# A change to a kernel

A Trainium2 kernel in Tile for eight cores. Each change is traced through the code before it is run; then its result is given, and at the end why.

## The inputs

From the reference program:

~~~python
kernel_name = 'mk_vit_tower_d1_tok_img1024_r4_64fd41'
~~~

The reference program's inputs, by name, type and shape, before any split over the cores:

~~~text
x: bfloat16 [4, 5, 128, 128]
L0_tok_W: bfloat16 [320, 256]
L0_tok_gamma: bfloat16 [256]
L0_attn_ln_w: bfloat16 [256]
L0_attn_ln_b: bfloat16 [256]
L0_attn_W_qkv: bfloat16 [256, 768]
L0_attn_b_qkv: bfloat16 [768]
L0_attn_W_proj: bfloat16 [256, 256]
L0_attn_b_proj: bfloat16 [256]
L0_ffn_router_w: bfloat16 [256, 8]
L0_ffn_w_in: bfloat16 [8, 256, 256]
L0_ffn_b_in: bfloat16 [8, 256]
L0_ffn_w_out: bfloat16 [8, 256, 256]
L0_ffn_b_out: bfloat16 [8, 256]
~~~

## The kernel

This version passes the check below. Lines that stand in the diff are not repeated here, as marked.

~~~python
from concourse import bass, mybir
F32 = mybir.dt.float32
BF = mybir.dt.bfloat16
FP = mybir.dt.float16
# ... lines 5 to 324 stand in the diff
~~~

## The check

Each version is built for the chip and then run in the instruction-level simulator with its race detector on. The run must end, and the outputs must be finite and agree with the reference within bounds. A version can fail by a data race, a semaphore race, a deadlock, NaN or inf, wrong values, a read of memory that it has not written, or a refusal by the build. The simulator fills memory that was never written with NaN and refuses most reads of bytes that still belong to an earlier tile. Tile gives a tile its slot at its first write; tiles of one tag take their slots in the order in which the code first writes them, while other ready work may be reordered; a deadlock over slots is found when the kernel is built. The race detector takes semaphore waits and drains, with what follows from them, as order. Queue order serves between TensorE's matmuls and transposes, except in the row-tile case below; on another engine it does not order a compute instruction's write after an earlier compute instruction's read, whatever the distance. It also counts as data races, when nothing orders them, two engines on one PSUM bank and 32-partition quadrant, reads included; two matmuls from different row tiles of one tiling mode into one bank and quadrant; and two Pool instructions in which different Q7 cores both read or both write the same 16 partitions, the cores being counted from each operand's start partition. A wait on an engine's compute instruction covers its earlier compute instructions. Most reads of SBUF or PSUM bytes last written under another tensor's name are refused, padding included.

## Change 1, to the kernel above

~~~diff
--- before.py
+++ after.py
@@ -5,320 +5,345 @@
 ALU = mybir.AluOpType
 ACTF = mybir.ActivationFunctionType
 AX = mybir.AxisListType
+ET = mybir.EngineType
 EPS = 1e-5
 SHIFT = 40.0
+N = 256
 def input_shard_spec():
     return {"x": (("core_a", "core_b"), None, None, None)}
 def kernel(tc, ins, outs):
     nc = tc.nc
     V, S, G, T = nc.vector, nc.scalar, nc.gpsimd, nc.tensor
     out = outs[0]
-    pid = nc.partition_id(engines=[mybir.EngineType.PE])
-    own = pid % 2
     with (
         tc.sbuf_pool(name="sb", bufs=1) as sb,
         tc.psum_pool(name="pm", bufs=4) as pm,
         tc.psum_pool(name="ps", bufs=2) as ps,
     ):
-        def pt(shape, dt=F32):
-            return pm.tile(shape, dt, tag="m", name="pmt")
-        S.preload_act_table_set("natural_log_exp_and_others")
-        xt = sb.tile([40, 16, 128], BF, name="xt")
-        for c in range(5):
-            eng = nc.sync if c % 2 == 0 else nc.scalar
-            eng.dma_start(out=xt[8 * c:8 * c + 8], in_=ins["x"][0, c].rearrange("(h p) w -> p h w", p=8))
-        Wt = sb.tile([40, 8, 256], BF, name="Wt")
-        nc.scalar.dma_start(out=Wt[:], in_=ins["L0_tok_W"][:, :].rearrange("(f q) d -> f q d", q=8))
-        vecs = sb.tile([8, 128], BF, name="vecs")
-        gbc = sb.tile([128, 256], BF, name="gbc")
-        nc.sync.dma_start(out=vecs[0:2], in_=ins["L0_tok_gamma"][:].rearrange("(a b) -> a b", b=128))
-        nc.sync.dma_start(out=vecs[2:4], in_=ins["L0_attn_ln_w"][:].rearrange("(a b) -> a b", b=128))
-        nc.sync.dma_start(out=vecs[4:6], in_=ins["L0_attn_ln_b"][:].rearrange("(a b) -> a b", b=128))
-        nc.sync.dma_start(out=vecs[6:8], in_=ins["L0_attn_b_qkv"][512:768].rearrange("(a b) -> a b", b=128))
-        wqkv = sb.tile([128, 2, 768], BF, name="wqkv")
-        nc.sync.dma_start(out=wqkv[:], in_=ins["L0_attn_W_qkv"][:, :].rearrange("(c p) n -> p c n", p=128))
-        bqrow = sb.tile([1, 256], BF, name="bqrow")
-        nc.scalar.dma_start(out=bqrow[:], in_=ins["L0_attn_b_qkv"][0:256].rearrange("(a b) -> a b", a=1))
-        wp = sb.tile([128, 2, 256], BF, name="wp")
-        nc.sync.dma_start(out=wp[:], in_=ins["L0_attn_W_proj"][:, :].rearrange("(c p) n -> p c n", p=128))
-        bprow = sb.tile([1, 256], BF, name="bprow")
-        nc.scalar.dma_start(out=bprow[:], in_=ins["L0_attn_b_proj"][:].rearrange("(a b) -> a b", a=1))
-        rw = sb.tile([128, 2, 8], BF, name="rw")
-        nc.scalar.dma_start(out=rw[:], in_=ins["L0_ffn_router_w"][:, :].rearrange("(c p) n -> p c n", p=128))
-        bin16 = sb.tile([16, 128], BF, name="bin16")
-        nc.scalar.dma_start(out=bin16[:], in_=ins["L0_ffn_b_in"][:, :].rearrange("e (c n) -> (e c) n", n=128))
-        bout = sb.tile([8, 256], BF, name="bout")
-        nc.scalar.dma_start(out=bout[:], in_=ins["L0_ffn_b_out"][:, :])
-        win = sb.tile([128, 8, 2, 256], BF, name="win")
-        wout = sb.tile([128, 8, 2, 256], BF, name="wout")
-        for q in range(2):
-            es = slice(4 * q, 4 * q + 4)
-            for c in range(2):
-                nc.sync.dma_start(out=win[:, es, c, :], in_=ins["L0_ffn_w_in"][es, c * 128:(c + 1) * 128, :].rearrange("e p n -> p e n"))
-        for q in range(2):
-            es = slice(4 * q, 4 * q + 4)
-            for c in range(2):
-                nc.sync.dma_start(out=wout[:, es, c, :], in_=ins["L0_ffn_w_out"][es, c * 128:(c + 1) * 128, :].rearrange("e p n -> p e n"))
-        idF = sb.tile([128, 128], FP, name="idF")
-        V.memset(idF[:], 0.0)
-        G.affine_select(out=idF[:], in_=idF[:], pattern=[[-1, 128]], compare_op=ALU.not_equal, fill=1.0, base=0, channel_multiplier=1)
-        idB = sb.tile([128, 128], BF, name="idB")
-        V.tensor_copy(out=idB[:], in_=idF[:])
-        Cm = sb.tile([128, 2, 256], FP, name="Cm")
-        V.memset(Cm[:], -1.0 / 256)
-        for c in range(2):
-            G.affine_select(out=Cm[:, c, c * 128:(c + 1) * 128], in_=Cm[:, c, c * 128:(c + 1) * 128], pattern=[[-1, 128]],
-                            compare_op=ALU.not_equal, fill=255.0 / 256, base=0, channel_multiplier=1)
-        inv = sb.tile([128, 128], BF, name="inv")
-        V.memset(inv[:], 1.0 / 256)
-        inve = sb.tile([128, 128], BF, name="inve")
-        V.memset(inve[:], EPS * EPS / 256)
-        onerow = sb.tile([1, 128], FP, name="onerow")
-        V.memset(onerow[:], 1.0)
-        eb = sb.tile([128, 8], F32, name="eb")
-        V.memset(eb[:], 2.718281828459045)
-        mh = sb.tile([128, 8], F32, name="mh")
-        V.memset(mh[:], -0.5)
-        e3c = sb.tile([128, 1], F32, name="e3c")
-        V.memset(e3c[:], EPS ** 3)
-        shc = sb.tile([128, 1], F32, name="shc")
-        V.memset(shc[:], -SHIFT)
-        ind = sb.tile([16, 16, 128], BF, name="ind")
-        wq = sb.tile([128, 2, 16, 32], FP, name="wq")
-        wk = sb.tile([128, 2, 16, 32], FP, name="wk")
-        wv = sb.tile([128, 2, 256], FP, name="wv")
-        G.memset(wq[:], 0.0)
-        G.memset(wk[:], 0.0)
-        bq = sb.tile([1, 16, 32], FP, name="bq")
-        V.memset(bq[:], 0.0)
-        va = sb.tile([128, 2, 16, 17], BF, name="va")
-        G.memset(va[:, :, :, 16:17], 1.0)
-        vps = pt([128, 8], BF)
-        T.transpose(out=vps[:], in_=vecs[:], identity=idB[0:8, 0:8])
-        col = sb.tile([128, 8], F32, name="col")
-        V.tensor_copy(out=col[:], in_=vps[:])
-        lnb = sb.tile([128, 2], BF, name="lnb")
-        V.tensor_copy(out=lnb[:], in_=vps[:, 4:6])
-        GC = sb.tile([128, 2, 256], FP, name="GC")
-        for c in range(2):
-            V.tensor_scalar(out=GC[:, c, :], in0=Cm[:, c, :], scalar1=col[:, c:c + 1], scalar2=None, op0=ALU.mult)
-        CGC = sb.tile([128, 2, 256], FP, name="CGC")
-        CG = sb.tile([128, 2, 256], FP, name="CG")
-        pg = pt([128, 2, 256])
-        for c in range(2):
-            for k in range(2):
-                T.matmul(out=pg[:, c, :], lhsT=Cm[:, k, c * 128:(c + 1) * 128], rhs=GC[:, k, :], start=(k == 0), stop=(k == 1))
-        S.copy(out=CGC[:], in_=pg[:])
-        tb = sb.tile([128, 2, 2, 128], FP, name="tb")
-        xv = xt[:].rearrange("f h w -> f (h w)").rearrange("f (t s q) -> f q s t", s=2, q=8)
-        for d in range(2):
-            pT = pt([128, 2, 128])
-            for q in range(8):
-                T.matmul(out=pT[:], lhsT=Wt[:, q, d * 128:(d + 1) * 128], rhs=xv[:, q], start=(q == 0), stop=(q == 7))
-            if d == 0:
-                V.tensor_copy(out=tb[:, d], in_=pT[:])
-            else:
-                S.copy(out=tb[:, d], in_=pT[:])
-        for c in range(2):
-            lw = col[:, 2 + c:3 + c]
-            G.tensor_scalar(out=wk[:, c, :, 0:16], in0=wqkv[:, c, 256:512].rearrange("p (h e) -> p h e", e=16), scalar1=lw, scalar2=None, op0=ALU.mult)
-            G.tensor_scalar(out=wq[:, c, :, 0:16], in0=wqkv[:, c, 0:256].rearrange("p (h e) -> p h e", e=16), scalar1=lw, scalar2=None, op0=ALU.mult)
-            G.tensor_scalar(out=wv[:, c, :], in0=wqkv[:, c, 512:768], scalar1=lw, scalar2=None, op0=ALU.mult)
-        uc = sb.tile([128, 2, 2, 128], FP, name="uc")
-        sqU = sb.tile([128, 2, 2, 128], BF, name="sqU")
-        sqT = sb.tile([128, 2, 2, 128], BF, name="sqT")
-        for c in range(2):
-            pu = pt([128, 256])
-            for k in range(2):
-                T.matmul(out=pu[:], lhsT=CGC[:, k, c * 128:(c + 1) * 128], rhs=tb[:, k].rearrange("p a t -> p (a t)"), start=(k == 0), stop=(k == 1))
-            V.tensor_copy(out=uc[:, c].rearrange("p a t -> p (a t)"), in_=pu[:])
-            S.activation(out=sqU[:, c].rearrange("p a t -> p (a t)"), in_=pu[:], func=ACTF.Square, scale=float((1 + EPS) ** 0.5))
-        for c in range(2):
-            pu = pt([128, 256])
-            for k in range(2):
-                T.matmul(out=pu[:], lhsT=Cm[:, k, c * 128:(c + 1) * 128], rhs=tb[:, k].rearrange("p a t -> p (a t)"), start=(k == 0), stop=(k == 1))
-            S.activation(out=sqT[:, c].rearrange("p a t -> p (a t)"), in_=pu[:], func=ACTF.Square)
-        def ownsl(t, c):
-            return t[:, c, bass.ds(own, 1), :].rearrange("p a t -> p (a t)")
-        pb = pt([128, 128])
-        for n, (sq, w) in enumerate(((sqU, inv), (sqT, inve))):
-            for c in range(2):
-                T.matmul(out=pb[:], lhsT=w[:], rhs=ownsl(sq, c), start=(n == 0 and c == 0), stop=(n == 1 and c == 1))
-        s2bc = sb.tile([128, 128], F32, name="s2bc")
-        lnv = sb.tile([128, 128], F32, name="lnv")
-        S.activation(out=lnv[:], in_=pb[:], func=ACTF.Ln, bias=e3c[:])
-        S.activation(out=s2bc[:], in_=lnv[:], func=ACTF.Exp, scale=-0.5)
-        stdr = sb.tile([1, 128], FP, name="stdr")
-        S.activation(out=stdr[:], in_=lnv[0:1, :], func=ACTF.Exp, scale=0.5)
-        pc = pt([128, 4])
-        for half in range(2):
-            for n, (sq, w) in enumerate(((sqU, inv), (sqT, inve))):
-                for c in range(2):
-                    T.matmul(out=pc[:, half:half + 1], lhsT=sq[:, c, half, :], rhs=w[:, 0:1], start=(n == 0 and c == 0), stop=(n == 1 and c == 1))
-        for n, sq in enumerate((sqU, sqT)):
-            for c in range(2):
-                T.matmul(out=pc[:, 2 + n:3 + n], lhsT=ownsl(sq, c), rhs=inv[:, 0:1], start=(c == 0), stop=(c == 1))
-        s2c = sb.tile([128, 2], F32, name="s2c")
-        pcs = sb.tile([128, 4], F32, name="pcs")
-        V.tensor_scalar(out=pcs[:, 0:2], in0=pc[:, 0:2], scalar1=EPS ** 3, scalar2=None, op0=ALU.add)
-        V.tensor_scalar(out=pcs[:, 2:4], in0=pc[:, 2:4], scalar1=1.0, scalar2=None, op0=ALU.mult)
-        G.tensor_tensor(out=s2c[:], in0=pcs[:, 0:2], in1=mh[:, 0:2], op=ALU.pow)
-        ksc = sb.tile([128, 2], F32, name="ksc")
-        V.tensor_scalar(out=ksc[:], in0=s2c[:], scalar1=0.25, scalar2=None, op0=ALU.mult)
-        pq0 = pt([1, 256])
-        for c in range(2):
-            T.matmul(out=pq0[:], lhsT=lnb[:, c:c + 1], rhs=wqkv[:, c, 0:256], start=(c == 0), stop=(c == 1))
-        V.tensor_tensor(out=bq[:, :, 0:16], in0=pq0[:].rearrange("a (h e) -> a h e", e=16), in1=bqrow[:].rearrange("a (h e) -> a h e", e=16), op=ALU.add)
-        kT = sb.tile([128, 4, 256], FP, name="kT")
-        pk = ps.tile([128, 4, 256], F32, tag="s", name="pk")
-        for g in range(4):
-            for c in range(2):
-                T.matmul(out=pk[:, g, :], lhsT=wk[:, c, 4 * g:4 * g + 4, :].rearrange("p h e -> p (h e)"),
-                         rhs=uc[:, c].rearrange("p a t -> p (a t)"), start=(c == 0), stop=(c == 1))
-        S.copy(out=kT[:, 0:2], in_=pk[:, 0:2])
-        V.tensor_copy(out=kT[:, 2:4], in_=pk[:, 2:4])
-        qT = sb.tile([128, 4, 128], FP, name="qT")
-        pq = pt([128, 4, 128])
-        for g in range(4):
-            for c in range(2):
-                T.matmul(out=pq[:, g, :], lhsT=wq[:, c, 4 * g:4 * g + 4, :].rearrange("p h e -> p (h e)"), rhs=ownsl(uc, c), start=(c == 0), stop=False)
-            T.matmul(out=pq[:, g, :], lhsT=bq[:, 4 * g:4 * g + 4, :].rearrange("p h e -> p (h e)"), rhs=stdr[:], start=False, stop=True)
-        V.tensor_tensor(out=qT[:], in0=pq[:], in1=s2bc[:].unsqueeze(1).to_broadcast([128, 4, 128]), op=ALU.mult)
-        pv = pt([128, 2, 256])
-        for half in range(2):
-            for c in range(2):
-                T.matmul(out=pv[:, half, :], lhsT=uc[:, c, half, :], rhs=wv[:, c, :], start=(c == 0), stop=(c == 1))
-            S.activation(out=va[:, half, :, 0:16], in_=pv[:, half, :].rearrange("p (h e) -> p h e", e=16), func=ACTF.Identity, scale=s2c[:, half:half + 1])
-        P = sb.tile([128, 4, 2, 4, 128], BF, name="P")
-        o = sb.tile([128, 256], BF, name="o")
-        oT = sb.tile([128, 2, 128], BF, name="oT")
-        den = sb.tile([128, 16], F32, name="den")
-        for r in range(2):
-            st = [ps.tile([128, 2, 2, 2, 128], F32, tag="s", name="st") for _ in range(2)]
-            for kc in range(2):
-                for gg in range(2):
-                    g = 2 * r + gg
-                    for i in range(4):
-                        T.matmul(out=st[i // 2][:, i % 2, kc, gg, :], lhsT=kT[32 * i:32 * i + 32, g, kc * 128:(kc + 1) * 128],
-                                 rhs=qT[32 * i:32 * i + 32, g, :], start=True, stop=True)
-            for a in range(2):
-                for kc in range(2):
-                    S.activation(out=P[:, 2 * a:2 * a + 2, kc, 2 * r:2 * r + 2, :], in_=st[a][:, :, kc],
-                                 func=ACTF.Exp, scale=ksc[:, kc:kc + 1], bias=shc[:])
-            po = pt([128, 8, 17])
-            for i in range(4):
-                for gg in range(2):
-                    h = 4 * (2 * r + gg) + i
-                    for kc in range(2):
-                        T.matmul(out=po[:, 4 * gg + i, :], lhsT=P[:, i, kc, 2 * r + gg, :], rhs=va[:, kc, h, :], start=(kc == 0), stop=(kc == 1))
-            dn = den[:, 8 * r:8 * r + 8]
-            V.reciprocal(out=dn, in_=po[:, :, 16])
-            V.tensor_tensor(out=o[:, 128 * r:128 * r + 128].rearrange("p (h e) -> p h e", e=16), in0=po[:, :, 0:16],
-                            in1=dn.unsqueeze(2).to_broadcast([128, 8, 16]), op=ALU.mult)
-            pot = pt([128, 128], BF)
-            T.transpose(out=pot[:], in_=o[:, 128 * r:128 * r + 128], identity=idB[:])
-            V.tensor_copy(out=oT[:, r, :], in_=pot[:])
-        pg2 = pt([128, 2, 256])
-        for c in range(2):
-            for k in range(2):
-                T.matmul(out=pg2[:, c, k * 128:(k + 1) * 128], lhsT=GC[:, k, c * 128:(c + 1) * 128], rhs=idF[:], start=True, stop=True)
-        S.copy(out=CG[:], in_=pg2[:])
-        m = sb.tile([128, 4], F32, name="m")
-        r_c, s1_c = m[:, 0:1], m[:, 1:2]
-        rt = sb.tile([128, 2], F32, name="rt")
-        V.tensor_scalar(out=rt[:, 0:1], in0=pcs[:, 3:4], scalar1=EPS, scalar2=None, op0=ALU.add)
-        V.tensor_scalar(out=m[:, 2:3], in0=pcs[:, 3:4], scalar1=EPS, scalar2=EPS, op0=ALU.add, op1=ALU.mult)
-        V.tensor_scalar(out=rt[:, 1:2], in0=pcs[:, 2:3], scalar1=1.0 / (1 + EPS), scalar2=m[:, 2:3], op0=ALU.mult, op1=ALU.add)
-        G.tensor_tensor(out=m[:, 0:2], in0=rt[:], in1=mh[:, 0:2], op=ALU.pow)
-        pr = pt([128, 2, 256])
-        for n, mat in enumerate((CG, CGC)):
-            for c in range(2):
-                T.matmul(out=pr[:, n, :], lhsT=ownsl(tb, c), rhs=mat[:, c, :], start=(c == 0), stop=(c == 1))
-        tmp = sb.tile([128, 256], F32, name="tmp")
-        V.tensor_scalar(out=tmp[:], in0=pr[:, 0, :], scalar1=r_c, scalar2=None, op0=ALU.mult)
-        res = sb.tile([128, 256], F32, name="res")
-        V.scalar_tensor_tensor(out=res[:], in0=pr[:, 1, :], scalar=s1_c, in1=tmp[:], op0=ALU.mult, op1=ALU.add)
-        bvp = pt([128, 2])
-        for f in range(2):
-            for c in range(2):
-                T.matmul(out=bvp[:, f:f + 1], lhsT=wqkv[:, c, 512 + f * 128:640 + f * 128], rhs=lnb[:, c:c + 1], start=(c == 0), stop=(c == 1))
-        bv = sb.tile([128, 2], BF, name="bv")
-        V.tensor_tensor(out=bv[:], in0=bvp[:], in1=col[:, 6:8], op=ALU.add)
-        bpp = pt([1, 256])
-        for c in range(2):
-            T.matmul(out=bpp[:], lhsT=bv[:, c:c + 1], rhs=wp[:, c, :], start=(c == 0), stop=(c == 1))
-        bp = sb.tile([1, 256], FP, name="bp")
-        V.tensor_tensor(out=bp[:], in0=bpp[:], in1=bprow[:], op=ALU.add)
-        G.tensor_copy(out=ind[:], in_=idB[0:16, 0:16].unsqueeze(2).to_broadcast([16, 16, 128]))
-        py = pt([128, 256])
-        T.matmul(out=py[:], lhsT=onerow[:], rhs=bp[:], start=True, stop=False)
-        for c in range(2):
-            T.matmul(out=py[:], lhsT=oT[:, c, :], rhs=wp[:, c, :], start=False, stop=(c == 1))
-        h2 = sb.tile([128, 256], F32, name="h2")
-        V.tensor_tensor(out=h2[:], in0=py[:], in1=res[:], op=ALU.add)
-        bst = sb.tile([128, 6], F32, name="bst")
-        V.bn_stats(out=bst[:], in_=h2[:])
-        mv = sb.tile([128, 2], F32, name="mv")
-        V.bn_aggr(out=mv[:], in_=bst[:])
-        rs3 = sb.tile([128, 1], F32, name="rs3")
-        V.tensor_scalar(out=rs3[:], in0=mv[:, 1:2], scalar1=EPS, scalar2=None, op0=ALU.add)
-        G.tensor_tensor(out=rs3[:], in0=rs3[:], in1=mh[:, 0:1], op=ALU.pow)
-        x2 = sb.tile([128, 256], BF, name="x2")
-        V.tensor_scalar(out=x2[:], in0=h2[:], scalar1=mv[:, 0:1], scalar2=rs3[:], op0=ALU.subtract, op1=ALU.mult)
-        x2T = sb.tile([128, 2, 128], BF, name="x2T")
-        for c in range(2):
-            px2 = pt([128, 128], BF)
-            T.transpose(out=px2[:], in_=x2[:, c * 128:(c + 1) * 128], identity=idB[:])
-            if c == 0:
-                V.tensor_copy(out=x2T[:, c, :], in_=px2[:])
-            else:
-                S.copy(out=x2T[:, c, :], in_=px2[:])
-        pl = pt([128, 8])
-        for c in range(2):
-            T.matmul(out=pl[:], lhsT=x2T[:, c, :], rhs=rw[:, c, :], start=(c == 0), stop=(c == 1))
-        top = sb.tile([128, 8], F32, name="top")
-        V.max(out=top[:], in_=pl[:])
-        ld = sb.tile([128, 8], F32, name="ld")
-        V.tensor_scalar(out=ld[:], in0=pl[:], scalar1=top[:, 0:1], scalar2=None, op0=ALU.subtract)
-        ex = sb.tile([128, 8], F32, name="ex")
-        G.tensor_tensor(out=ex[:], in0=eb[:], in1=ld[:], op=ALU.pow)
-        sm = sb.tile([128, 1], F32, name="sm")
-        V.tensor_reduce(out=sm[:], in_=ex[:], axis=AX.X, op=ALU.add)
-        V.reciprocal(out=sm[:], in_=sm[:])
-        gm = sb.tile([128, 8], F32, name="gm")
-        V.scalar_tensor_tensor(out=gm[:], in0=pl[:], scalar=top[:, 1:2], in1=ex[:], op0=ALU.is_ge, op1=ALU.mult)
-        gate = sb.tile([128, 8], F32, name="gate")
-        V.tensor_scalar(out=gate[:], in0=gm[:], scalar1=sm[:], scalar2=None, op0=ALU.mult)
-        gateb = sb.tile([128, 8], BF, name="gateb")
-        V.tensor_copy(out=gateb[:], in_=gate[:])
-        pgt = pt([8, 128], BF)
-        T.transpose(out=pgt[:], in_=gateb[:], identity=idB[:])
-        gT = sb.tile([8, 128], BF, name="gT")
-        V.tensor_copy(out=gT[:], in_=pgt[:])
-        pbo = pt([128, 256])
-        T.matmul(out=pbo[:], lhsT=gT[:], rhs=bout[:], start=True, stop=True)
-        acc = sb.tile([128, 256], F32, name="acc")
-        V.tensor_tensor(out=acc[:], in0=h2[:], in1=pbo[:], op=ALU.add)
-        hT = sb.tile([128, 8, 2, 128], BF, name="hT")
+        every = sb.tile([128, 8, 256], BF, name="every")
         mine = sb.tile([128, 256], BF, name="mine")
-        every = sb.tile([128, 8, 256], BF, name="every")
-        for q in range(2):
-            pe = ps.tile([128, 4, 2, 128], F32, tag="s", name="pe")
-            for b2 in range(2):
-                e0 = 4 * q + 2 * b2
-                T.matmul(out=pe[:, 2 * b2:2 * b2 + 2].rearrange("p e c t -> p (e c t)"), lhsT=bin16[:], rhs=ind[:, 2 * e0:2 * e0 + 4].rearrange("k j t -> k (j t)"), start=True, stop=False)
-                for e in range(e0, e0 + 2):
-                    for c in range(2):
-                        for k in range(2):
-                            T.matmul(out=pe[:, e - 4 * q, c, :], lhsT=win[:, e, k, c * 128:(c + 1) * 128], rhs=x2T[:, k, :], start=False, stop=(e == e0 + 1 and c == 1 and k == 1))
-                S.activation(out=hT[:, e0:e0 + 2], in_=pe[:, 2 * b2:2 * b2 + 2], func=ACTF.Gelu_apprx_tanh)
-        for e in range(8):
-            py = pt([128, 256])
-            for c in range(2):
-                T.matmul(out=py[:], lhsT=hT[:, e, c, :], rhs=wout[:, e, c, :], start=(c == 0), stop=(c == 1))
-            V.scalar_tensor_tensor(out=(mine if e == 7 else acc)[:], in0=py[:], scalar=gate[:, e:e + 1], in1=acc[:], op0=ALU.mult, op1=ALU.add)
+        with tc.manual_schedule():
+            body(nc, tc, sb, pm, ps, ins, mine)
         with tc.collective(replica_groups=[list(range(8))], shared_outs=[every[:]], sems=1) as cc:
             (recv,) = cc.sems
             cc.remote_dma_broadcast_einops(every[:], mine[:], remote_sem=recv, repeat="R p f -> S p R f")
             cc.wait_inc(recv, 16, acquire=[every[:]])
         nc.sync.dma_start(out=out[:, :, :].rearrange("b (p s) d -> p b (s d)", s=2), in_=every[:].rearrange("p (b s) d -> p b (s d)", s=2))
+def body(nc, tc, sb, pm, ps, ins, mine):
+    V, S, G, T = nc.vector, nc.scalar, nc.gpsimd, nc.tensor
+    def pt(shape, dt=F32):
+        return pm.tile(shape, dt, tag="m", name="pmt")
+    def st(shape, dt, name):
+        return sb.tile(shape, dt, name=name)
+    S.preload_act_table_set("natural_log_exp_and_others")
+    xt = st([40, 16, 128], BF, "xt")
+    for c in range(5):
+        (nc.sync if c % 2 == 0 else nc.scalar).dma_start(out=xt[8 * c:8 * c + 8], in_=ins["x"][0, c].rearrange("(h p) w -> p h w", p=8))
+    Wt = st([40, 8, 256], BF, "Wt")
+    nc.sync.dma_start(out=Wt[:], in_=ins["L0_tok_W"][:, :].rearrange("(f q) d -> f q d", q=8))
+    gbc = st([128, 256], BF, "gbc")
+    nc.sync.dma_start(out=gbc[:], in_=ins["L0_tok_gamma"][:].rearrange("(a b) -> a b", a=1).to_broadcast([128, 256]))
+    cols = st([128, 6, 2], BF, "cols")
+    def colload(i, ap):
+        with nc.allow_non_contiguous_dma("column"):
+            nc.sync.dma_start(out=cols[:, i, :], in_=ap.rearrange("(c p) -> p c", p=128))
+    colload(0, ins["L0_tok_gamma"][:])
+    wqkv = st([128, 2, 768], BF, "wqkv")
+    nc.sync.dma_start(out=wqkv[:], in_=ins["L0_attn_W_qkv"][:, :].rearrange("(c p) n -> p c n", p=128))
+    colload(1, ins["L0_attn_ln_w"][:])
+    colload(2, ins["L0_attn_ln_b"][:])
+    colload(3, ins["L0_attn_b_qkv"][0:256])
+    wp = st([128, 2, 256], BF, "wp")
+    nc.sync.dma_start(out=wp[:], in_=ins["L0_attn_W_proj"][:, :].rearrange("(c p) n -> p c n", p=128))
+    colload(4, ins["L0_attn_b_qkv"][512:768])
+    colload(5, ins["L0_attn_b_proj"][:])
+    win = st([128, 8, 2, 256], BF, "win")
+    wout = st([128, 8, 2, 256], BF, "wout")
+    rw = st([128, 2, 8], BF, "rw")
+    bin16 = st([16, 128], BF, "bin16")
+    bout = st([8, 256], BF, "bout")
+    nc.sync.dma_start(out=rw[:], in_=ins["L0_ffn_router_w"][:, :].rearrange("(c p) n -> p c n", p=128))
+    nc.sync.dma_start(out=bin16[:], in_=ins["L0_ffn_b_in"][:, :].rearrange("e (c n) -> (e c) n", n=128))
+    for c in range(2):
+        nc.sync.dma_start(out=win[:, :, c, :], in_=ins["L0_ffn_w_in"][:, c * 128:(c + 1) * 128, :].rearrange("e p n -> p e n"))
+    for c in range(2):
+        nc.sync.dma_start(out=wout[:, :, c, :], in_=ins["L0_ffn_w_out"][:, c * 128:(c + 1) * 128, :].rearrange("e p n -> p e n"))
+    nc.sync.dma_start(out=bout[:], in_=ins["L0_ffn_b_out"][:, :])
+    wz = st([128, 512], BF, "wz")
+    V.memset(wz[:], 0.0)
+    idF = st([128, 128], FP, "idF")
+    V.memset(idF[:], 0.0)
+    Cm = st([128, 2, 257], FP, "Cm")
+    V.memset(Cm[:, :, 0:256], -1.0 / N)
+    V.memset(Cm[:, :, 256:257], 1.0 / N)
+    G.affine_select(out=idF[:], in_=idF[:], pattern=[[-1, 128]], compare_op=ALU.not_equal, fill=1.0, base=0, channel_multiplier=1)
+    for c in range(2):
+        blk = Cm[:, c, c * 128:(c + 1) * 128]
+        G.affine_select(out=blk, in_=blk, pattern=[[-1, 128]], compare_op=ALU.not_equal, fill=255.0 / N, base=0, channel_multiplier=1)
+    inv = st([128, 128], BF, "inv")
+    V.memset(inv[:], 1.0 / N)
+    inve = st([128, 128], BF, "inve")
+    V.memset(inve[:], EPS * EPS / N)
+    mh = st([128, 2], F32, "mh")
+    V.memset(mh[:], -0.5)
+    e3c = st([128, 1], F32, "e3c")
+    V.memset(e3c[:], EPS ** 3)
+    shc = st([128, 1], F32, "shc")
+    V.memset(shc[:], -SHIFT)
+    one1 = st([1, 1], F32, "one1")
+    V.memset(one1[:], 1.0)
+    va = st([128, 2, 16, 17], BF, "va")
+    V.memset(va[:, :, :, 16:17], 1.0)
+    mk = st([128, 2, 4], F32, "mk")
+    V.memset(mk[:], 1.0)
+    G.affine_select(out=mk[:], in_=mk[:], pattern=[[-16, 2], [-32, 4]], compare_op=ALU.is_ge, fill=0.0, base=0, channel_multiplier=1)
+    G.affine_select(out=mk[:], in_=mk[:], pattern=[[16, 2], [32, 4]], compare_op=ALU.is_ge, fill=0.0, base=15, channel_multiplier=-1)
+    mask = st([128, 2], F32, "mask")
+    V.tensor_reduce(out=mask[:], in_=mk[:], axis=AX.X, op=ALU.add)
+    ind = st([16, 16, 128], BF, "ind")
+    G.tensor_copy(out=ind[:], in_=idF[0:16, 0:16].unsqueeze(2).to_broadcast([16, 16, 128]))
+    pw = pt([128, 512])
+    for _ in range(8):
+        T.matmul(out=pw[:], lhsT=wz[:, 0:128], rhs=wz[:], start=True, stop=True)
+    pid = nc.partition_id(engines=[ET.PE, ET.DVE])
+    own = pid % 2
+    colf = st([128, 6, 2], F32, "colf")
+    gs = st([128, 2], F32, "gs")
+    ct = st([128, 2], F32, "ct")
+    CGC = st([128, 2, 257], FP, "CGC")
+    V.tensor_reduce(out=gs[:, 0:1], in_=gbc[:], axis=AX.X, op=ALU.add)
+    V.tensor_copy(out=colf[:, 0, :], in_=cols[:, 0, :])
+    V.tensor_scalar(out=gs[:, 1:2], in0=gs[:, 0:1], scalar1=1.0 / (N * N), scalar2=None, op0=ALU.mult)
+    V.tensor_scalar(out=ct[:], in0=colf[:, 0, :], scalar1=-1.0 / N, scalar2=gs[:, 1:2], op0=ALU.mult, op1=ALU.add)
+    for c in range(2):
+        V.tensor_scalar(out=CGC[:, c, 0:256], in0=gbc[:], scalar1=-1.0 / N, scalar2=ct[:, c:c + 1], op0=ALU.mult, op1=ALU.add)
+        blk = CGC[:, c, c * 128:(c + 1) * 128]
+        V.scalar_tensor_tensor(out=blk, in0=idF[:], scalar=colf[:, 0, c:c + 1], in1=blk, op0=ALU.mult, op1=ALU.add)
+    V.tensor_scalar(out=CGC[:, :, 256:257], in0=ct[:].unsqueeze(2), scalar1=-1.0, scalar2=None, op0=ALU.mult)
+    tb = st([128, 2, 2, 128], FP, "tb")
+    tbf = tb[:].rearrange("p c a t -> p c (a t)")
+    xv = xt[:].rearrange("f h w -> f (h w)").rearrange("f (t s q) -> f q s t", s=2, q=8)
+    pT = [pt([128, 256]) for _ in range(2)]
+    pu = ps.tile([128, 2, 512], F32, tag="s", name="pu")
+    pc = ps.tile([128, 2, 512], F32, tag="s", name="pc")
+    for d in range(2):
+        for q in range(8):
+            T.matmul(out=pT[d][:].rearrange("p (a t) -> p a t", a=2), lhsT=Wt[:, q, d * 128:(d + 1) * 128], rhs=xv[:, q], start=(q == 0), stop=(q == 7))
+        if d == 0:
+            V.tensor_copy(out=tbf[:, d], in_=pT[d][:])
+        else:
+            S.copy(out=tbf[:, d], in_=pT[d][:])
+    for k in range(2):
+        for c in range(2):
+            T.matmul(out=pu[:, c, 0:256], lhsT=CGC[:, k, c * 128:(c + 1) * 128], rhs=tbf[:, k], start=(k == 0), stop=(k == 1))
+        for c in range(2):
+            T.matmul(out=pc[:, c, 0:256], lhsT=Cm[:, k, c * 128:(c + 1) * 128], rhs=tbf[:, k], start=(k == 0), stop=(k == 1))
+    ucl = st([128, 2, 256], FP, "ucl")
+    sqU = st([128, 2, 256], BF, "sqU")
+    sqT = st([128, 2, 256], BF, "sqT")
+    V.tensor_copy(out=colf[:, 1:6, :], in_=cols[:, 1:6, :])
+    for c in range(2):
+        V.tensor_scalar(out=ucl[:, c], in0=pu[:, c, 0:256], scalar1=colf[:, 1, c:c + 1], scalar2=None, op0=ALU.mult)
+    for c in range(2):
+        S.activation(out=sqU[:, c], in_=pu[:, c, 0:256], func=ACTF.Square, scale=float((1 + EPS) ** 0.5))
+    for c in range(2):
+        S.activation(out=sqT[:, c], in_=pc[:, c, 0:256], func=ACTF.Square)
+    def ownsl(t, c):
+        return t[:, c, bass.ds(own * 128, 128)]
+    pb = pt([128, 256])
+    pk = [pt([128, 256]) for _ in range(2)]
+    s2bc = st([128, 256], F32, "s2bc")
+    lnv = st([128, 256], F32, "lnv")
+    T.matmul(out=pb[:], lhsT=inv[:], rhs=sqU[:, 0], start=True, stop=False)
+    for c in range(2):
+        for g in range(2):
+            T.matmul(out=pk[g][:], lhsT=wqkv[:, c, 256 + 128 * g:384 + 128 * g], rhs=ucl[:, c], start=(c == 0), stop=(c == 1))
+        if c == 0:
+            T.matmul(out=pb[:], lhsT=inv[:], rhs=sqU[:, 1], start=False, stop=False)
+    T.matmul(out=pb[:], lhsT=inve[:], rhs=sqT[:, 0], start=False, stop=False)
+    T.matmul(out=pb[:], lhsT=inve[:], rhs=sqT[:, 1], start=False, stop=True)
+    S.activation(out=lnv[:], in_=pb[:], func=ACTF.Ln, bias=e3c[:])
+    S.activation(out=s2bc[:], in_=lnv[:], func=ACTF.Exp, scale=-0.5)
+    pq = pt([128, 2, 128])
+    for g in range(2):
+        for c in range(2):
+            T.matmul(out=pq[:, g, :], lhsT=wqkv[:, c, 128 * g:128 * g + 128], rhs=ownsl(ucl, c), start=(c == 0), stop=(c == 1))
+    pbc = pt([128, 8])
+    for j in range(4):
+        for c in range(2):
+            o0 = (128 * j) if j < 2 else (512 + 128 * (j - 2))
+            T.matmul(out=pbc[:, j:j + 1], lhsT=wqkv[:, c, o0:o0 + 128], rhs=cols[:, 2, c:c + 1], start=(c == 0), stop=(c == 1))
+    bqv = st([128, 4], F32, "bqv")
+    V.tensor_tensor(out=bqv[:], in0=pbc[:, 0:4], in1=colf[:, 3:5, :].rearrange("p a b -> p (a b)"), op=ALU.add)
+    pv = pt([128, 2, 256])
+    for half in range(2):
+        for c in range(2):
+            T.matmul(out=pv[:, half, :], lhsT=ucl[:, c, half * 128:half * 128 + 128], rhs=wqkv[:, c, 512:768], start=(c == 0), stop=(c == 1))
+    kT = st([128, 2, 256], FP, "kT")
+    qs = st([128, 2, 128], FP, "qs")
+    qx = st([128, 2, 2, 128], FP, "qx")
+    V.tensor_tensor(out=kT[:, 0], in0=pk[0][:], in1=s2bc[:], op=ALU.mult)
+    V.tensor_tensor(out=qs[:], in0=pq[:], in1=s2bc[:, bass.ds(own * 128, 128)].unsqueeze(1).to_broadcast([128, 2, 128]), op=ALU.mult)
+    for par in range(2):
+        V.tensor_scalar(out=qx[:, 0, par, :], in0=qs[:, 0], scalar1=bqv[:, 0:1], scalar2=mask[:, par:par + 1], op0=ALU.add, op1=ALU.mult)
+    V.tensor_tensor(out=kT[:, 1], in0=pk[1][:], in1=s2bc[:], op=ALU.mult)
+    for par in range(2):
+        V.tensor_scalar(out=qx[:, 1, par, :], in0=qs[:, 1], scalar1=bqv[:, 1:2], scalar2=mask[:, par:par + 1], op0=ALU.add, op1=ALU.mult)
+    P = st([128, 4, 2, 2, 2, 128], BF, "P")
+    o = st([128, 256], FP, "o")
+    oT = st([128, 2, 128], FP, "oT")
+    den = st([128, 16], F32, "den")
+    def scores(u):
+        g, a = u // 2, u % 2
+        s = ps.tile([128, 2, 2, 2, 128], F32, tag="s", name="sc")
+        for kc in range(2):
+            for b in range(2):
+                i = 2 * a + b
+                T.matmul(out=s[:, b, kc].rearrange("p a t -> p (a t)"), lhsT=kT[32 * i:32 * i + 32, g, kc * 128:(kc + 1) * 128],
+                         rhs=qx[32 * i:32 * i + 32, g].rearrange("p a t -> p (a t)"), start=True, stop=True)
+        S.activation(out=P[:, u], in_=s[:], func=ACTF.Exp, scale=0.25, bias=shc[:])
+    def av(u):
+        po = pt([128, 4, 17])
+        for j in range(4):
+            for kc in range(2):
+                T.matmul(out=po[:, j, :], lhsT=P[:, u, j // 2, kc, j % 2, :], rhs=va[:, kc, 4 * u + j, :], start=(kc == 0), stop=(kc == 1))
+        dn = den[:, 4 * u:4 * u + 4]
+        V.reciprocal(out=dn, in_=po[:, :, 16])
+        V.tensor_tensor(out=o[:, 64 * u:64 * u + 64].rearrange("p (h e) -> p h e", e=16), in0=po[:, :, 0:16],
+                        in1=dn.unsqueeze(2).to_broadcast([128, 4, 16]), op=ALU.mult)
+    def trans(c):
+        pot = pt([128, 128], FP)
+        T.transpose(out=pot[:], in_=o[:, 128 * c:128 * c + 128], identity=idF[:])
+        V.tensor_copy(out=oT[:, c, :], in_=pot[:])
+    scores(0)
+    scores(1)
+    s2c = st([128, 2], F32, "s2c")
+    ps2 = pt([128, 8])
+    for half in range(2):
+        T.matmul(out=ps2[:, half:half + 1], lhsT=s2bc[0:1, half * 128:half * 128 + 128], rhs=one1[:], start=True, stop=True)
+    V.tensor_copy(out=s2c[:], in_=ps2[:, 0:2])
+    for half in range(2):
+        V.tensor_scalar(out=va[:, half, :, 0:16], in0=pv[:, half, :].rearrange("p (h e) -> p h e", e=16), scalar1=s2c[:, half:half + 1], scalar2=None, op0=ALU.mult)
+    pst = pt([128, 8])
+    for n, sq in enumerate((sqU, sqT)):
+        for c in range(2):
+            T.matmul(out=pst[:, n:n + 1], lhsT=ownsl(sq, c), rhs=inv[:, 0:1], start=(c == 0), stop=(c == 1))
+    m = st([128, 4], F32, "m")
+    rt = st([128, 2], F32, "rt")
+    V.tensor_scalar(out=rt[:, 0:1], in0=pst[:, 1:2], scalar1=EPS, scalar2=None, op0=ALU.add)
+    V.tensor_scalar(out=m[:, 2:3], in0=rt[:, 0:1], scalar1=EPS, scalar2=None, op0=ALU.mult)
+    V.tensor_scalar(out=rt[:, 1:2], in0=pst[:, 0:1], scalar1=1.0 / (1 + EPS), scalar2=m[:, 2:3], op0=ALU.mult, op1=ALU.add)
+    G.tensor_tensor(out=m[:, 0:2], in0=rt[:], in1=mh[:, 0:2], op=ALU.pow)
+    V.tensor_tensor(out=m[:, 3:4], in0=m[:, 0:1], in1=m[:, 1:2], op=ALU.add)
+    WpC = st([128, 2, 257], FP, "WpC")
+    wm = st([128, 2], F32, "wm")
+    V.tensor_reduce(out=wm[:], in_=wp[:], axis=AX.X, op=ALU.add)
+    V.tensor_scalar(out=wm[:], in0=wm[:], scalar1=1.0 / N, scalar2=None, op0=ALU.mult)
+    for c in range(2):
+        V.tensor_scalar(out=WpC[:, c, 0:256], in0=wp[:, c, :], scalar1=wm[:, c:c + 1], scalar2=None, op0=ALU.subtract)
+    V.tensor_copy(out=WpC[:, :, 256:257], in_=wm[:].unsqueeze(2))
+    bvp = st([128, 2, 2], FP, "bvp")
+    V.tensor_copy(out=bvp[:, 0], in_=bqv[:, 2:4])
+    V.tensor_copy(out=bvp[:, 1], in_=colf[:, 5, :])
+    pr = pt([128, 257])
+    for c in range(2):
+        T.matmul(out=pr[:], lhsT=ownsl(tbf, c), rhs=CGC[:, c, :], start=(c == 0), stop=(c == 1))
+    res = st([128, 257], FP, "res")
+    V.tensor_scalar(out=res[:, 0:256], in0=pr[:, 0:256], scalar1=m[:, 3:4], scalar2=None, op0=ALU.mult)
+    V.tensor_scalar(out=res[:, 256:257], in0=pr[:, 256:257], scalar1=m[:, 0:1], scalar2=None, op0=ALU.mult)
+    scores(2)
+    av(0)
+    py = pt([128, 257])
+    T.matmul(out=py[:], lhsT=idF[:], rhs=res[:], start=True, stop=False)
+    for c in range(2):
+        T.matmul(out=py[:], lhsT=bvp[:, 0, c:c + 1].to_broadcast([128, 128]), rhs=WpC[:, c, :], start=False, stop=False)
+        T.matmul(out=py[:], lhsT=bvp[:, 1, c:c + 1].to_broadcast([128, 128]), rhs=Cm[:, c, :], start=False, stop=False)
+    scores(3)
+    S.preload_act_table_set("gelu_apprx_tanh_and_others")
+    av(1)
+    trans(0)
+    T.matmul(out=py[:], lhsT=oT[:, 0, :], rhs=WpC[:, 0, :], start=False, stop=False)
+    av(2)
+    av(3)
+    trans(1)
+    T.matmul(out=py[:], lhsT=oT[:, 1, :], rhs=WpC[:, 1, :], start=False, stop=True)
+    pes = []
+    for q in range(2):
+        pe = ps.tile([128, 4, 2, 128], F32, tag="s", name="pe")
+        pes.append(pe)
+        for b2 in range(2):
+            e0 = 4 * q + 2 * b2
+            T.matmul(out=pe[:, 2 * b2:2 * b2 + 2].rearrange("p e c t -> p (e c t)"), lhsT=bin16[:], rhs=ind[:, 2 * e0:2 * e0 + 4].rearrange("k j t -> k (j t)"), start=True, stop=False)
+    h2 = st([128, 256], FP, "h2")
+    junk = st([128, 256], BF, "junk")
+    ss = st([128, 4], F32, "ss")
+    dg = st([128, 128], FP, "dg")
+    S.activation(out=junk[:], in_=py[:, 0:256], func=ACTF.Square, scale=1.0 / 16, accum_out=ss[:, 0:1])
+    V.tensor_copy(out=h2[:], in_=py[:, 0:256])
+    V.tensor_scalar(out=ss[:, 1:2], in0=ss[:, 0:1], scalar1=EPS, scalar2=None, op0=ALU.add)
+    G.tensor_tensor(out=ss[:, 2:3], in0=ss[:, 1:2], in1=mh[:, 0:1], op=ALU.pow)
+    V.tensor_copy(out=ss[:, 3:4], in_=py[:, 256:257])
+    V.tensor_scalar(out=dg[:], in0=idF[:], scalar1=ss[:, 2:3], scalar2=None, op0=ALU.mult)
+    x2T = st([128, 2, 128], BF, "x2T")
+    px = [pt([128, 128]) for _ in range(2)]
+    for c in range(2):
+        T.matmul(out=px[c][:], lhsT=h2[:, c * 128:(c + 1) * 128], rhs=dg[:], start=True, stop=True)
+    V.tensor_copy(out=x2T[:, 0, :], in_=px[0][:])
+    S.copy(out=x2T[:, 1, :], in_=px[1][:])
+    pl = pt([128, 8])
+    for c in range(2):
+        T.matmul(out=pl[:], lhsT=x2T[:, c, :], rhs=rw[:, c, :], start=(c == 0), stop=(c == 1))
+    hT = st([128, 8, 2, 128], BF, "hT")
+    def inproj(pr_):
+        e0 = 2 * pr_
+        pe = pes[pr_ // 2]
+        for e in range(e0, e0 + 2):
+            for c in range(2):
+                for k in range(2):
+                    T.matmul(out=pe[:, e % 4, c, :], lhsT=win[:, e, k, c * 128:(c + 1) * 128], rhs=x2T[:, k, :], start=False, stop=(e == e0 + 1 and c == 1 and k == 1))
+    def gelu(pr_):
+        S.activation(out=hT[:, 2 * pr_:2 * pr_ + 2], in_=pes[pr_ // 2][:, (2 * pr_) % 4:(2 * pr_) % 4 + 2], func=ACTF.Gelu_apprx_tanh)
+    acc = st([128, 256], F32, "acc")
+    gate = st([128, 8], F32, "gate")
+    def outproj(e, last=False):
+        pe_ = pt([128, 256])
+        for c in range(2):
+            T.matmul(out=pe_[:], lhsT=hT[:, e, c, :], rhs=wout[:, e, c, :], start=(c == 0), stop=(c == 1))
+        V.scalar_tensor_tensor(out=(mine if last else acc)[:], in0=pe_[:], scalar=gate[:, e:e + 1], in1=acc[:], op0=ALU.mult, op1=ALU.add)
+    inproj(0)
+    gx = st([128, 5, 8], F32, "gx")
+    top, ld, th, ex, gm = [gx[:, i, :] for i in range(5)]
+    sm = st([128, 2], F32, "sm")
+    V.max(out=top, in_=pl[:])
+    V.tensor_scalar(out=ld, in0=pl[:], scalar1=gx[:, 0, 0:1], scalar2=None, op0=ALU.subtract)
+    S.activation(out=th, in_=ld, func=ACTF.Tanh, scale=0.5)
+    gelu(0)
+    V.scalar_tensor_tensor(out=gm, in0=pl[:], scalar=gx[:, 0, 1:2], in1=pl[:], op0=ALU.is_ge, op1=ALU.bypass)
+    V.tensor_scalar(out=ex, in0=th, scalar1=-1.0, scalar2=1.0, op0=ALU.mult, op1=ALU.add)
+    V.reciprocal(out=ex, in_=ex)
+    V.scalar_tensor_tensor(out=ex, in0=th, scalar=1.0, in1=ex, op0=ALU.add, op1=ALU.mult)
+    V.tensor_reduce(out=sm[:, 0:1], in_=ex, axis=AX.X, op=ALU.add)
+    V.reciprocal(out=sm[:, 1:2], in_=sm[:, 0:1])
+    V.scalar_tensor_tensor(out=gate[:], in0=ex, scalar=sm[:, 1:2], in1=gm, op0=ALU.mult, op1=ALU.mult)
+    gateh = st([128, 8], FP, "gateh")
+    V.tensor_copy(out=gateh[:], in_=gate[:])
+    V.tensor_scalar(out=acc[:], in0=py[:, 0:256], scalar1=ss[:, 3:4], scalar2=None, op0=ALU.add)
+    inproj(1)
+    gelu(1)
+    pgt = pt([8, 128], FP)
+    T.transpose(out=pgt[:], in_=gateh[:], identity=idF[:])
+    gT = st([8, 128], FP, "gT")
+    V.tensor_copy(out=gT[:], in_=pgt[:])
+    outproj(0)
+    pbo = pt([128, 256])
+    T.matmul(out=pbo[:], lhsT=gT[:], rhs=bout[:], start=True, stop=True)
+    V.tensor_tensor(out=acc[:], in0=acc[:], in1=pbo[:], op=ALU.add)
+    outproj(1)
+    inproj(2)
+    gelu(2)
+    outproj(2)
+    outproj(3)
+    inproj(3)
+    gelu(3)
+    for e in range(4, 8):
+        outproj(e, last=(e == 7))
~~~

### Trace

1. Hunks in order.
 - Header: adds `ET` and `N = 256`.
 - `kernel`: `partition_id` moves into `body`; `every` and `mine` are allocated early; the compute runs under `tc.manual_schedule()`.
 - Loads: `gbc` becomes a broadcast load, `cols` replaces `vecs`, and the row biases go away.
 - Constants: `Cm` gets column 256; `mk`/`mask`, `one1` and `wz` are new; `CGC` is formed on Vector.
 - Attention: `ucl`, 8-head groups with masked `qx`, `scores(u)` in tag "s" (2 slots of 2 banks), `av(u)` in tag "m" (4 slots of 1 bank).
 - Residual and projection: one long group in `py` [128, 257], with `WpC`, `Cm` and `bvp`.
 - Router and FFN: exp through Tanh, pieces `inproj`, `gelu`, `outproj`, with `pes` opened early.

2. PSUM space. Tag "m" takes 4 banks; tag "s" has `[128, 2, 2, 2, 128]` F32 = 4096 B, 2 banks, times 2 slots = 4 banks. The total is 8. `py` and `pr` rows are 257*4 = 1028 B, inside one bank.

3. Can slots of "m" block in the written order? `pw`, `pT[0]`, `pT[1]` and `pb` fill four; `pw` and both `pT` are over by the time `pk[0]`, `pk[1]` and `pq` are written. Then `pbc` needs the slot of `pb`, whose last reader `S.activation(out=lnv[:], in_=pb[:]...` stands before `pq`. At `pv` the live tiles are `pk[0]`, `pk[1]` and `pq`; `pbc` ended at the `bqv` add, written before `pv`. So one slot is free, taken from the free pool. `pv` ends at the `va` writes; `pst` and `pr` end at their reads.

4. The same from `py` on. `py` lives until `V.tensor_scalar(out=acc[:], in0=py[:, 0:256]...`. Beside it stand one `po` or `pot` at a time, then `px[0]`, `px[1]` and `pl`: at most 4 even if nothing were freed early. `pgt`, `pbo` and the `outproj` tiles come after `py` and `pl` are read out. In "s": `pu`, `pc`, four scores, two `pes`; each predecessor two places back has its last reader written earlier (`Exp` of scores 2 and 3 before `pes`). No cycle.

5. Accumulation groups. `pu[:, c, 0:256]` has a 512-element pitch, so c=0 and c=1 are separate banks, and the k-outer order is safe. `pb` and `pk` interleave in three separate banks. `pq`, `pv`, `pbc`, `po` and `pst` share one bank per tile but finish one group before the next start; a start clears bits, not data, by the Trainium skill's PSUM page. `py` has one start, `idF` with `res`, then `start=False` until `oT[:, 1, :]`. In `pe`, the bias matmul covers all 512 columns of its bank with the start, and `inproj` adds afterwards.

6. Row tiles. In `scores`, i = 2a+b selects the row tile and `s[:, b, kc]` the bank: b=0 in bank 0, b=1 in bank 1, since one b is 2*2*128*4 = 2048 B. Trip u=0: tiles 0 and 1; u=3: tiles 2 and 3. No two row tiles share a bank inside a tile. Reuse of the slot waits for the Activation `Exp`. Closed by the index `b`.

7. Bank sharing between engines. `ucl` (Vector) and `sqU` (Scalar) both read `pu`; `junk` (Scalar) and `h2` (Vector) both read `py`. Tile serialises same-bank pairs within a tensor. `gelu(0)` reads bank 0 of `pes[0]` while `inproj(1)` writes bank 1.

8. `CGC` algebra. Entry (i,j) should be δ·g_i − g_i/N − g_j/N + S/N². The code gives `gbc*(-1/N) + ct`, `ct = -g/N + S/N²`, plus `idF*g` on the diagonal block. It is symmetric, as the `lhsT` use needs. Column 256 is `-ct` = g_i/N − S/N², which yields the mean of G·C·t. Scaled by r (`m[:, 0:1]`) it is the mean of the first norm; the centred part takes r + s1 in `m[:, 3:4]`. This equals the old `r*CG + s1*CGC`, since the `CGC` part has zero mean.

9. Heads. `mk` keeps 16par+32j ≤ p ≤ 16par+32j+15, and the sum over j gives `mask` = 1 where (p mod 32)//16 = par. Head = 8g+2i+par = 4u+2b+par; `av` reads `P[:, u, j // 2, kc, j % 2, :]` with `va[:, kc, 4 * u + j, :]`. For u=3, j=3: head 15, b=1, par=1. Matches. The dropped key bias adds a constant per query and cancels in the softmax. The value bias enters as `bvp[:, 0]` through `WpC`, right because normalised weights sum to one.

10. Projection and second norm. `WpC` is the row-centred `wp` with its mean in column 256; `Cm` column 256 is 1/N. So `py[:, 0:256]` is centred, column 256 is the mean, and the Square with scale 1/16 sums to the variance. `dg` scales in the transposing matmul; `acc` adds `ss[:, 3:4]` back.

11. Router. e^x = (1+th)/(1−th), th = tanh(x/2), x ≤ 0, so the denominator lies in [1, 2]. `gate = ex * 1/sum * gm` as before.

12. `V.scalar_tensor_tensor(out=gm, in0=pl[:], ..., in1=pl[:], op0=ALU.is_ge, op1=ALU.bypass)` has two PSUM tensor inputs. Is it harmful? The Trainium skill's PSUM page says the second is then read as zeros with no error. `bypass` keeps the comparison and ignores in1, so `gm` stays 0 or 1. A refusal by the builder is not stated, but this is the least certain operand.

13. Other operands. Matmuls mixing BF and FP (`wqkv` with `ucl`, `gT` with `bout`) join two 2-byte types; the F32 pair `s2bc`/`one1` is uniform. The Trainium skill does not forbid the mix. Stationary step 0 for `bvp` lies inside the weight-load step range. Transposes keep FP in and out with 128 columns.

14. Written before read: `va` column 16 by memset and 0:16 by Vector; `m`, `ss`, `gx` and `gs` column by column; `Cm`, `CGC` and `WpC` over all 257 columns; `xt` 5*8 = 40 rows. `ps2`, `pst` and `pbc` are read only in columns written. `own` is loaded for PE and DVE, the only engines that use it.

15. No fault follows from the printed lines. The riskiest access is the double PSUM read, closed by `op1=ALU.bypass`; next is `pv`'s slot, closed by the `bqv` read written before it. The forecast is a pass, with some doubt on a builder refusal.

Verdict before the run: it passes the check (chance of passing: 76 in 100).

### Result

The version was refused by the build.

~~~text
AssertionError: scalar_tensor_tensor: in0 and in1 cannot both be in PSUM; an instruction reads at most one non-scalar input from PSUM (copy one to SBUF first)
~~~

## Trying a fix

Step 12 singled out this operand pair. The message's `in0` and `in1` are both `pl[:]` in the `gm` instruction, `pl` being a tile of the PSUM pool. `op1=ALU.bypass` does not excuse the second input, so the comparison needs the one-input `V.tensor_scalar`. No other printed Vector line pairs two PSUM tensors.

~~~diff
--- before.py
+++ after.py
@@ -319,5 +319,5 @@
     S.activation(out=th, in_=ld, func=ACTF.Tanh, scale=0.5)
     gelu(0)
-    V.scalar_tensor_tensor(out=gm, in0=pl[:], scalar=gx[:, 0, 1:2], in1=pl[:], op0=ALU.is_ge, op1=ALU.bypass)
+    V.tensor_scalar(out=gm, in0=pl[:], scalar1=gx[:, 0, 1:2], scalar2=None, op0=ALU.is_ge)
     V.tensor_scalar(out=ex, in0=th, scalar1=-1.0, scalar2=1.0, op0=ALU.mult, op1=ALU.add)
     V.reciprocal(out=ex, in_=ex)
~~~

The patched line has one tensor input from PSUM and a per-partition scalar from SBUF, and still writes 1 or 0 for each logit. It adds no tile and leaves the instruction count and space alone. The build stopped here, so later lines are untried: the transpose into `pgt`, the matmul of FP `gT` with BF `bout`, then races and values in the simulator. A pass is more likely than not. Chance of passing: 74 in 100.

The patched version passed the check.

The run confirms that the operand pair was the refused one: the patched version builds and agrees with the reference within bounds in the simulator, including the mixed FP `gT` and BF `bout` matmul. It was not run on a chip. The patch cures the fault: the second PSUM read is gone and `gm` keeps the same comparison. It adds no order and gives up no part of the change. The one-input form was not the only way out, as the try's "needs" suggests: the message itself offers a copy of one operand to SBUF.

## Why change 1 failed

The deciding rule is a limit of one tensor input from PSUM for a Vector instruction. The builder asserts it, and the Trainium skill's PSUM page gives it too, with pointer scalars exempt. It goes by where an operand lives, not by whether the ALU operation uses it. Before the change, the `gm` line took `ex[:]`, an SBUF tile, as in1; that protected it.

On a chip. The build refuses this version, so no program exists and nothing reaches a chip.

The trace in hindsight. Step 12 went wrong. It quoted the right line, saw "two PSUM tensor inputs" and cited what happens to the second, then let `op1=ALU.bypass` close it. It took the restriction to concern only the value of in1 and left a refusal as a doubt. The cited page limits the number of PSUM tensor inputs, whatever the ALU operation does with them, so the step should have ended as a finding. Step 15 repeated the closure and forecast a pass.

Step 13 does not decide the case: it names `wqkv` with `ucl` as a mix of BF and FP, and `ucl = st([128, 2, 256], FP, "ucl")` makes it one. `gT` with `bout` is a real mix too, and the patched version passed with it.

To carry over. When a change rewrites a two-input Vector instruction, trace each tensor input to its pool and allow at most one in PSUM; an input that the ALU operation ignores still counts, while the output and a pointer scalar do not.
